# A change to a kernel

A Trainium2 kernel in Tile. Each change is traced through the code before it is run; then its result is given, and at the end why.

## The inputs

The reference program's inputs, by name, type and shape:

~~~text
x: float32 [4, 192, 128, 128]
L0_conv_w_qkv: float32 [768, 192, 1, 1]
L0_conv_w_dw: float32 [768, 1, 3, 3]
L0_conv_w_proj: float32 [192, 192, 1, 1]
L0_conv_w_fc1: float32 [12, 192, 1, 1]
L0_conv_b_fc1: float32 [12]
L0_conv_w_fc2: float32 [192, 12, 1, 1]
L0_conv_b_fc2: float32 [192]
L0_conv_temperature: float32 [8, 1, 1]
L1_conv_pos_w: float32 [192, 1, 3, 3]
L1_conv_pos_b: float32 [192]
L1_conv_qkv_w: float32 [576, 192]
L1_conv_proj_w: float32 [192, 192]
~~~

## The kernel

This version passes the check below. Parts that the changes do not touch are left out, as marked.

~~~python
from contextlib import ExitStack
import concourse.bass as bass
import concourse.tile as tile
from concourse import mybir
from concourse._compat import with_exitstack
F32 = mybir.dt.float32
BF16 = mybir.dt.bfloat16
AF = mybir.ActivationFunctionType
ALU = mybir.AluOpType
AX = mybir.AxisListType
B, C, H, W = 4, 192, 128, 128
HEADS0 = 8
CH0 = C // HEADS0
# ... lines 14 to 16 left out
G = 64
NG = 3
RB = 4
NB = H // RB
PX = RB * W
RING = 12
RING_V = 16
SPARE = 3
# ... lines 25 to 29 left out
STRIP = 32
ENGINES = "PE DVE POOL ACT SP DMA".split()
class Schedule:
# ... lines 33 to 36 left out
    def add(self, engine, rank, cost, run, after=(), shape=None, latency=LATENCY):
        op = dict(engine=engine, rank=rank, cost=cost, run=run, shape=shape, latency=latency, seq=len(self.ops))
        op.update(after=list(after), first=[], users=[], issued=[])
        self.ops.append(op)
        return op
    def hold(self, pool, bufs, first, last):
        self.pools.setdefault((pool, bufs), []).append((first, last))
    def order(self):
        import heapq
        for (_, bufs), held in self.pools.items():
            held.sort(key=lambda h: (h[0]["rank"], h[0]["seq"]))
            for i, (first, _) in enumerate(held):
                if i >= bufs:
                    first["after"] += held[i - bufs][1]
                if i and held[i - 1][0] is not first:
                    first["first"].append(held[i - 1][0])
        for op in self.ops:
            op["left"] = len(op["after"]) + len(op["first"])
            for o in op["after"]:
                o["users"].append(op)
            for o in op["first"]:
                o["issued"].append(op)
# ... lines 59 to 61 left out
        for op in self.ops:
            if not op["left"]:
                heapq.heappush(events, (0.0, op["seq"]))
        def release(op, now):
            op["left"] -= 1
            op["ready"] = max(op.get("ready", 0.0), now)
            if not op["left"]:
                heapq.heappush(events, (op["ready"], op["seq"]))
        while events:
            now = events[0][0]
            while events and events[0][0] <= now:
                seq = heapq.heappop(events)[1]
                if seq >= 0:
                    ready[self.ops[seq]["engine"]].append(self.ops[seq])
            for engine, ops in ready.items():
# ... lines 77 to 85 left out
                out.append(op)
# ... lines 87 to 93 left out
def runs(n, dy, size, reflect):
    p, i = divmod(n, NB)
    out = []
    for o in range(RB):
# ... lines 98 to 102 left out
        at = (p * H + r) % size
# ... lines 104 to 108 left out
        out.append([at, 1, o])
# ... lines 110 to 117 left out
    def tile(self, shape, dtype, tag, name):
        at = self.given * self.width % self.whole.shape[1]
        self.given += 1
        return self.whole[:, at : at + self.width]
class Stage:
    def __init__(self, ctx, tc, prefix, sbuf, psum, pools={}, change=(0.13, 0.05)):
        self.nc, self.bufs = tc.nc, {**sbuf, **psum}
        self.schedule, self.tiles, self.written, self.readers = Schedule(*change), {}, {}, {}
        self.pools = dict(pools)
        for n, k in self.bufs.items():
# ... lines 128 to 130 left out
            self.pools[n] = ctx.enter_context(tc.tile_pool(name=prefix + n, bufs=k, **space))
    def hold(self, tag, first, *last):
        self.schedule.hold(tag, self.bufs[tag], first, list(last))
    def tile(self, tag, key, shape=(128, PX), dtype=F32):
        t = self.tiles[key] = self.pools[tag].tile(list(shape), dtype, tag=tag, name="_".join(map(str, key)))
        return t
# ... lines 137 to 139 left out
    def read(self, kind, m, n, dy, op):
        for b in reached(n, dy):
            if b // NB == n // NB:
                op["after"] += self.written[kind, m, b]
                self.readers.setdefault((kind, m, b), []).append(op)
    def repeat(self, ring, kind, m, n, size, rank=None):
# ... lines 146 to 148 left out
        after = self.written[kind, m, n] + self.readers.get((kind, m, n - size // RB), [])
        rank = after[0]["rank"] + 0.01 if rank is None else rank
        self.written[kind, m, n].append(self.schedule.add("ACT", rank, 0.55, (run,), after))
    def run(self, tc):
        with tc.manual_schedule():
# ... lines 154 to 158 left out
FULL, COLS, ROWS, QUADS, QUARTERS = "128x128", "128x64", "64x128", "128x32", "64x64"
HALVES = [slice(0, G), slice(G, 128)]
EXTRA = 2 * B * CH0 + B
SM = EXTRA + B * 2 * CH0
# ... lines 163 to 274 left out
def channel_attention_then_dilated_attention(ctx: ExitStack, tc: tile.TileContext, d, out: bass.AP):
    nc = tc.nc
    x = d["x"]
    const = ctx.enter_context(tc.tile_pool(name="const", bufs=1))
    dram = ctx.enter_context(tc.tile_pool(name="dram", bufs=1, space=bass.MemoryType.DRAM))
# ... lines 280 to 283 left out
    mix1, mix2, biases = [], [], []
    for b in range(B):
        mix1.append(const.tile([128, C], F32, tag=f"mix1{b}", name=f"mix1{b}"))
        mix2.append(const.tile([128, C], F32, tag=f"mix2{b}", name=f"mix2{b}"))
    for p in range(B // 2):
        biases.append(const.tile([128, NG], F32, tag=f"bias{p}", name=f"bias{p}"))
    qk_dram = dram.tile([H, 2 * C, B, W], F32, tag="qk_dram", name="qk_dram")
    v_dram = dram.tile([B // 2, 128, H, 2, W], F32, tag="v_dram", name="v_dram")
    v2_dram = dram.tile([B, G, H, W], F32, tag="v2_dram", name="v2_dram")
    wts2, xv_p = (ctx.enter_context(tc.tile_pool(name=n, bufs=1)) for n in ("p2w", "p2xv"))
    lent = xv_p.tile([128, XV * PX], F32, tag="lent", name="lent")
    with ExitStack() as early:
        band_p, u_p = (early.enter_context(tc.tile_pool(name=n, bufs=k)) for n, k in (("pab", 1), ("pau", 2)))
        gate_w = early.enter_context(tc.tile_pool(name="p1g", bufs=1))
        gate_p = early.enter_context(tc.tile_pool(name="p1s", bufs=2))
        sums = []
        for p in range(B // 2):
# ... lines 301 to 304 left out
            sums.append((xsum, xcol, xrow))
# ... lines 306 to 308 left out
        def load_mix(b):
            nc.sync.dma_start(mix2[b][0:G], d["wp2"])
        loads = [(load_later, n, gate_w) for n in GATE] + [(load_later, n, wts2) for n in SECOND]
        loads += [(load_mix, b) for b in range(B)]
        project(tc, x, load, loads, sums, qk_dram, v_dram, v2_dram)
        gates = [
            lambda ps, p=p: gate_bias(nc, gate_p, ps, p, *sums[p], *(later[n] for n in GATE), biases[p])
            for p in range(B // 2)
        ]
        channel_attention(tc, d, load, qk_dram, mix1, mix2, band_p, u_p, gate_p, lent, gates)
        w2 = {n: later[n] for n in SECOND}
    second_pass(tc, x, w2, Slices(lent, PX), mix1, mix2, biases, v_dram, v2_dram, out)
def project(tc, x, load, other_loads, sums, qk_dram, v_dram, v2_dram):
    nc = tc.nc
    with ExitStack() as ctx:
        wts = ctx.enter_context(tc.tile_pool(name="p1w", bufs=1))
        wx, wx2, dwv = (load(wts, n) for n in ("wx", "wx2", "dwv"))
        stage = Stage(ctx, tc, "p1", dict(xt=4, xs=2, us=6, v=3, v2=3, side=3, ring=1), dict(pu=6, pa=1), change=(0.2, 3.9276))
# ... lines 327 to 329 left out
        ring.append(rings.tile([128, RING + SPARE, W + 2], F32, tag="ring2", name="ring2"))
        for r in ring:
            nc.gpsimd.memset(r[:, :, 0 : W + 2 : W + 1], 0.0)
        plan_projection(nc, stage, x, wx, wx2, dwv, vboth, ring, sums, qk_dram, v_dram, v2_dram)
        for i, run in enumerate(other_loads):
            stage.schedule.add("SP", 8 + i, 0.5, run)
        stage.run(tc)
def plan_projection(nc, stage, x, wx, wx2, dwv, vboth, ring, sums, qk_dram, v_dram, v2_dram):
    add, hold, tile_of, tiles = stage.schedule.add, stage.hold, stage.tile, stage.tiles
# ... lines 339 to 343 left out
    def loads(n):
# ... lines 345 to 347 left out
        for im in range(2):
            nc.sync.dma_start(t[HALVES[im], 2, :], flat(x[im0 + im, 128:C, rows, :]))
        if n % 2:
            other = tile_of("xs", ("xs", n))
            for im in range(2):
                nc.sync.dma_start(other[HALVES[1 - im]], flat(x[im0 + im, 128:C, rows, :]))
    def first_half(n, mt):
        for im in range(2):
# ... lines 356 to 358 left out
        for im in range(2):
            w = wx2[HALVES[im], mt * 128 : (mt + 1) * 128]
            mm(tiles["pu", n, mt, im], w, tiles["xt", n][HALVES[im], 2, :], start=False, stop=True)
    def shared_pair(n):
        for e in range(2):
            to = tile_of("pu", ("pu", n + e, 3, 2))
            of = tiles["xs", n + 1] if e else tiles["xt", n][:, 2, :]
            for im in range(2):
                half = HALVES[(im + e) % 2]
                mm(to[HALVES[im]], wx2[half, 2 * C + 128 :], of[half], start=True, stop=False)
    def shared_tile(n):
        for im in range(2):
            to = tiles["pu", n, 3, 2][HALVES[im]]
            mm(to, wx[:, 2 * C + 128 :], tiles["xt", n][:, im, :], start=False, stop=True)
    def qk_evict(n, mt, im):
        us = tiles.get(("us", n, mt)) or tile_of("us", ("us", n, mt), (128, RB, 2, W))
        nc.scalar.copy(us[:, :, im, :], rows3(tiles.pop(("pu", n, mt, im))))
    def qk_store(n, mt):
        im0, rows = place(n)
        nc.sync.dma_start(
            qk_dram[rows, mt * 128 : (mt + 1) * 128, im0 : im0 + 2, :].rearrange("h c b w -> c h (b w)"),
            tiles.pop(("us", n, mt)).rearrange("p h b w -> p h (b w)"),
        )
    def v_evict(n, m):
        at = n * RB % RING
        nc.scalar.copy(ring[m][:, at : at + RB, 1 : W + 1], rows3(tiles.pop(("pu", n, 3, m))))
    by_row = lambda a: a.rearrange("p r b w -> p (r b) w")
    def centre(n, shared):
        at = n * RB % RING
# ... lines 388 to 392 left out
        nc.scalar.activation(to, of, AF.Copy, scale=dwv[:, 2 if shared else 0, 4:5])
# ... lines 394 to 396 left out
        for at, length, o in runs(n, t // 3 - 1, RING, False):
# ... lines 398 to 407 left out
        for at, length, o in runs(n, t // 3 - 1, RING, False):
# ... lines 409 to 414 left out
    def side_sum(n, t):
        v, z = rows3(tiles["v", n, True]), rows3(tiles.pop(("side", n, t)))
# ... lines 417 to 419 left out
    def v_store(n, shared):
        im0, rows = place(n)
        t = tiles.pop(("v", n, shared))
# ... lines 423 to 426 left out
        for im in range(2):
            nc.sync.dma_start(flat(v2_dram[im0 + im, :, rows, :]), t[HALVES[im], :])
    def totals(n):
        p, i = divmod(n, NB)
        nc.vector.tensor_reduce(sums[p][0][:, :, i : i + 1], tiles["xt", n], AX.X, ALU.add)
    def edges(n, k):
        p, i = divmod(n, NB)
        nc.gpsimd.tensor_copy(
            sums[p][1][:, k, :, i * RB : (i + 1) * RB].rearrange("p c r -> p r c"),
            rows3(tiles["xt", n][:, k, :])[:, :, 0 : W : W - 1],
        )
    def edge_row(n, to, of):
        nc.vector.tensor_reduce(sums[n // NB][2][:, :, to : to + 1], tiles["xt", n][:, :, of : of + W], AX.X, ALU.add)
    def at(name, n, k=0):
        first, step = PLACES1.get(name) or PLACES1[f"{name}_{n % 2}"]
        return n + first + step * k
    load_ops, pairs = {}, {}
    def plan_products(n):
        if n % 2 == 0:
            for m in (n, n + 1):
                load_ops[m] = add("SP", at("loads", m), 0.5, (loads, m), latency=6.0)
            two = [load_ops[n], load_ops[n + 1]]
            pairs[n] = pairs[n + 1] = add("PE", at("shared_pair", n), 0.86, (shared_pair, n), two, QUARTERS)
# ... lines 450 to 453 left out
        for mt in range(4):
# ... lines 455 to 457 left out
            a = add("PE", at(f"first_half{kind}", n), 1.72, (first, *args), [load_op], FULL)
            b = add("PE", at(f"second_half{kind}", n), 0.86, (second, *args), [a], ROWS)
# ... lines 460 to 465 left out
            hold("us", evs[0], add("SP", at(f"qkst{mt}", n), 0.3, (qk_store, n, mt), evs, latency=5.0))
            evs[1]["first"].append(evs[0])
        last = add("PE", at("shared1", n), 0.86, (shared_tile, n), [shared], COLS)
        users.append(last)
# ... lines 470 to 474 left out
        users.append(add("DVE", at("totals", n), 1.65, (totals, n), [load_op]))
        users += [add("POOL", at("edges", n, k), 0.2, (edges, n, k), [load_op]) for k in range(3)]
        if n % NB == 0:
            users.append(add("DVE", at("edge_row", n), 0.5, (edge_row, n, 2, 0), [load_op]))
        if n % NB == NB - 1:
            users.append(add("DVE", at("edge_row", n), 0.5, (edge_row, n, 0, PX - W), [load_op]))
        hold("xt", load_op, *users)
    def first_half_v(n):
        for im in range(2):
            pu = tile_of("pu", ("pu", n, 3, im))
            mm(pu, wx[:, 2 * C : 2 * C + 128], tiles["xt", n][:, im, :], start=True, stop=False)
    def second_half_v(n):
        for im in range(2):
            w = wx2[HALVES[im], 2 * C : 2 * C + 128]
            mm(tiles["pu", n, 3, im], w, tiles["xt", n][HALVES[im], 2, :], start=False, stop=True)
    def plan_conv(n):
        prev = first = add("ACT", at("centre0", n), 1.1, (centre, n, False), latency=0.3)
        for j, t in enumerate(AROUND):
# ... lines 493 to 498 left out
        store = add("SP", at("vst0", n), 0.3, (v_store, n, False), [prev], latency=5.0)
# ... lines 500 to 502 left out
        for j, t in enumerate(AROUND):
# ... lines 504 to 507 left out
        store = add("SP", at("vst1", n), 0.3, (v_store, n, True), [prev], latency=5.0)
# ... lines 509 to 514 left out
def gate_bias(nc, st, ps_g, p, xsum, xcol, xrow, wl, wl2, dwl, fc1T, bfc1, fc2T, bfc2, wprojI, wprojT, bias):
# ... lines 516 to 518 left out
    sums = lambda name: ps_g.tile([128, SM], F32, tag="sm", name=name)
# ... lines 520 to 524 left out
    cut = small([128, 3, 3, 2], "cut")
    nc.vector.tensor_sub(reach[:, :, :, 1], tot.unsqueeze(2).to_broadcast([128, 3, 3]), xrow)
    for e, c in enumerate((1, 0)):
        nc.vector.tensor_copy(cut[:, :, :, e], col[:, :, c : c + 1].to_broadcast([128, 3, 3]))
        nc.vector.tensor_sub(cut[:, :, 0, e], cut[:, :, 0, e], xcol[:, :, c, H - 1])
        nc.vector.tensor_sub(cut[:, :, 2, e], cut[:, :, 2, e], xcol[:, :, c, 0])
        nc.vector.tensor_sub(reach[:, :, :, 2 * e], reach[:, :, :, 1], cut[:, :, :, e])
    yield
    taps = lambda a: a.rearrange("p y x -> p (y x)")
    lt = small([HALF, 2, 2, NT], "lt")
    for im in range(2):
        half = slice(im * G, (im + 1) * G)
        pl = sums(f"pl{p}_{im}")[:HALF, : 2 * NT].rearrange("p (m t) -> p m t", m=2)
        for m in range(2):
            cols = slice(m * HALF, (m + 1) * HALF)
            nc.tensor.matmul(pl[:, m, :], wl[:, cols], taps(reach[:, im]), start=True, stop=False)
            nc.tensor.matmul(pl[:, m, :], wl2[half, cols], taps(reach[half, 2]), start=False, stop=True)
        nc.vector.tensor_mul(lt[:, :, im, :], pl, dwl)
    pool = small([HALF, 2, 2], "pool")
    nc.vector.reduce_sum(pool, lt, axis=AX.X)
    nc.vector.tensor_scalar_mul(pool, pool, 1.0 / NPX)
    yield
    pf = sums(f"pf{p}")[:RED, :2]
    for s in range(2):
        nc.tensor.matmul(pf, fc1T[:, s, :], pool[:, s, :], start=s == 0, stop=s == 1)
    hid = small([RED, 2], "hid")
    nc.vector.tensor_scalar(hid, pf, bfc1, 0.0, ALU.add, ALU.max)
    yield
    pf2 = sums(f"pf2{p}")[:HALF, :4].rearrange("p (m b) -> p m b", m=2)
    for m in range(2):
        nc.tensor.matmul(pf2[:, m, :], fc2T[:, m * HALF : (m + 1) * HALF], hid, start=True, stop=True)
    gate, sig = small([HALF, 2, 2], "gate"), small([HALF, 2, 2], "sig")
    nc.vector.tensor_add(gate, pf2, bfc2.unsqueeze(2).to_broadcast([HALF, 2, 2]))
    nc.scalar.activation(sig, gate, AF.Sigmoid)
    nc.vector.tensor_mul(gate, gate, sig)
    yield
    pb = sums(f"pb{p}")[:, :NG]
    for im in range(2):
        half = slice(im * G, (im + 1) * G)
        for to, cols in ((pb[:, im : im + 1], slice(0, 128)), (pb[half, 2:3], slice(128, C))):
            for s in range(2):
                nc.tensor.matmul(to, wprojI[:, s, cols], gate[:, s, im : im + 1], start=s == 0, stop=s == 1)
    nc.vector.tensor_copy(bias, pb)
def channel_attention(tc, d, load, qk_dram, mix1, mix2, band_p, u_p, gate_p, lent, gates):
    nc = tc.nc
    with ExitStack() as ctx:
        q_p = ctx.enter_context(tc.tile_pool(name="paq", bufs=1))
# ... lines 572 to 578 stand in the diff
        ps_s = ctx.enter_context(tc.tile_pool(name="paps", bufs=1, space=bass.MemoryType.PSUM))
        bands = [band_p.tile([128, 4, 2, 3, STRIP], F32, tag=f"band{k}", name=f"band{k}") for k in range(2)]
        for band in bands:
            nc.gpsimd.memset(band, 0.0)
        part = fin.tile([128, B * CH0], F32, tag="part", name="part")
        nc.gpsimd.memset(part, 0.0)
        logits = fin.tile([CH0, B, 2, CH0], F32, tag="logits", name="logits")
        nq = fin.tile([CH0, B, 2], F32, tag="nq", name="nq")
# ... lines 587 to 593 stand in the diff
                few.rearrange("p e c x m -> p e (c x m)"),
# ... lines 595 to 602 stand in the diff
            for e in range(4):
                first = c0 + e * (CH0 // 4)
                for r in range(4):
                    to = (r + e) % 4 * STRIP
                    nc.sync.dma_start(
# ... lines 608 to 624 stand in the diff
                at = slice((r + e) % 4 * STRIP, (r + e) % 4 * STRIP + STRIP)
                nc.tensor.matmul(
                    pc[r * STRIP : (r + 1) * STRIP, :, to],
                    band[at, e, c, dx, :],
                    u[at, e, c, :].rearrange("p (b w) -> p b w", w=W)[:, :, of],
                    start=dx == 1,
                    stop=dx == 2,
                )
        def evicted(full, stats, ch, pc):
            nc.scalar.copy(full[:, :, :, ch, :], pc.rearrange("p b (v w) -> p b v w", w=2))
            for b in range(B):
                nc.vector.bn_stats(stats[:, b, ch, :], full[:, b, :, ch, :])
        def squares(hd, which, stats):
            flat = stats.rearrange("p b c s -> p (b c) s")
            sq = st.tile([128, B, CH0], F32, tag=f"sq{which}", name=f"sq{which}_{hd}")
            sqf = sq.rearrange("p b c -> p (b c)")
            nc.vector.tensor_mul(flat[:, :, 1:5:3], flat[:, :, 1:5:3], flat[:, :, 1:5:3])
            nc.vector.tensor_add(sqf, flat[:, :, 1], flat[:, :, 4])
            nc.vector.tensor_scalar_mul(sqf, sqf, float(W // 2))
            nc.vector.tensor_add(sqf, sqf, flat[:, :, 2])
            nc.vector.tensor_add(sqf, sqf, flat[:, :, 5])
            return sq
        def cut_taps(hd):
# ... lines 648 to 660 stand in the diff
            return u
        def cut_convolved(hd, edges, us, taps):
            pcut = {edge: ps_c.tile([128, B, W], F32, tag="pc", name=f"pcut{hd}_{edge}") for edge in edges}
            for dx in (1, 0, 2):
                to, of = shifted(dx)
                for edge in edges:
                    for which in range(2):
                        for h in range(2):
                            rows = slice(h * G, h * G + 2 * CH0)
                            at = (2 * which + (h + edge) % 2) * STRIP
                            nc.tensor.matmul(
                                pcut[edge][at : at + STRIP, :, to],
                                taps[rows, which, dx, :],
                                us[edge][rows, which].rearrange("p (b w) -> p b w", w=W)[:, :, of],
                                start=dx == 1,
                                stop=dx == 2,
                            )
            return pcut
        def cut_kept(hd, edge, pcut):
            s_cut = cut_p.tile([128, B, W], F32, tag="s_cut", name=f"s_cut{hd}_{edge}")
            nc.scalar.copy(s_cut, pcut[edge])
            return s_cut
        def cut_turned(hd, edge, s_cut):
            turned = ps_c.tile([128, B, 128], F32, tag="pc", name=f"turned{hd}_{edge}")
            for b in range(B):
                nc.tensor.transpose(turned[:, b, :], s_cut[:, b, :], ident)
            cut = cut_p.tile([128, B, 2, 2 * CH0], F32, tag=f"cut{edge}", name=f"cutT{hd}_{edge}")
            of = turned.rearrange("p b (k h c) -> p (b k) h c", k=2, h=2)[:, :, :, :CH0]
            nc.scalar.copy(
                cut.rearrange("p b k (h c) -> p (b k) h c", h=2), of[:, :, ::-1, :] if edge % 2 else of
            )
            return cut
        def cut_squares(hd, edge, cut, sums):
            square = st.tile([128, B, 2, 2 * CH0], F32, tag="square", name=f"square{hd}_{edge}")
            nc.vector.tensor_mul(square, cut, cut)
            for which, sq in enumerate(sums):
                for r in range(2):
                    mine = square[:, :, which].rearrange("p b (h r c) -> p b h r c", h=2, r=2)[:, :, :, r, :]
                    halves = sq.rearrange("p b (h c) -> p b h c", h=2)
                    nc.vector.tensor_add(halves, halves, mine)
# ... lines 701 to 715 stand in the diff
                        for im in range(B):
                            for edge, cut in enumerate(cuts):
                                nc.tensor.matmul(
                                    extra[:, im, :], cut[:, im, 0], cut[:, im, 1], start=edge == 0, stop=edge == 2
                                )
                    for e in range(2):
                        pair = lambda a: a[:, b, 2 * v + e].rearrange("p c w -> p (c w)")
                        nc.tensor.matmul(
                            gram[e * G : e * G + two, b, :], pair(q), pair(k), start=v == 0, stop=v == W // 4 - 1
                        )
# ... lines 726 to 733 stand in the diff
            other = st.tile([two, B, CH0], F32, tag="other", name=f"other{hd}")
            for r, to in enumerate((own, other)):
                pick_row = same_row[:, r : r + 1].unsqueeze(1).to_broadcast([two, B, CH0])
                mine = extra.rearrange("p b (h r c) -> p b h r c", h=2, r=2)[:, :, :, r, :]
                by_half = lambda a: a.rearrange("p b (h c) -> p b h c", h=2)
                nc.vector.tensor_mul(by_half(to), mine, by_half(pick_row))
            nc.vector.tensor_add(own, own, other)
            kept = st.tile([128, B, CH0, 2], F32, tag="kept", name=f"kept{hd}")
            for e in range(2):
                rows = slice(e * G, e * G + two)
                nc.vector.tensor_mul(
                    kept[rows],
                    gram[rows].rearrange("p b (c w) -> p b c w", w=2),
                    same[rows].unsqueeze(1).unsqueeze(1).to_broadcast([two, B, CH0, 2]),
                )
                nc.vector.reduce_sum(part[rows], kept[rows].rearrange("p b c w -> p (b c) w"), axis=AX.X)
            sm = sums[:CH0]
            nc.tensor.matmul(
                sm[:, B * CH0 : 2 * B * CH0], ones[:, :CH0], sk.rearrange("p b c -> p (b c)"), start=True, stop=True
            )
            for b in range(B):
                nc.tensor.matmul(
                    sm[:, 2 * B * CH0 + b : 2 * B * CH0 + b + 1], sq[:, b, :], ones[:, :1], start=True, stop=True
                )
            nc.tensor.matmul(sm[:, : B * CH0], fold, part, start=True, stop=False)
            nc.tensor.matmul(
                sm[:, : B * CH0], fold_rows, own.rearrange("p b c -> p (b c)"), start=False, stop=True
            )
            by_image = lambda a: a.rearrange("p (b c) -> p b c", b=B)
            nc.vector.tensor_copy(logits[:, :, hd % 2, :], by_image(sm[:, : B * CH0]))
            nc.vector.tensor_copy(nk[:, :, hd % 2, :], by_image(sm[:, B * CH0 : 2 * B * CH0]))
            nc.vector.tensor_copy(nq[:, :, hd % 2], sm[:, 2 * B * CH0 : EXTRA])
        def finish(hd):
            rows, norm_q, norm_k = logits[:, :, hd % 2, :], nq[:, :, hd % 2], nk[:, :, hd % 2, :]
            wide = lambda a: a.unsqueeze(2).to_broadcast([CH0, B, CH0])
            for a in (norm_q, norm_k):
                nc.scalar.activation(a, a, AF.Sqrt)
            yield
            for a in (norm_q, norm_k):
                nc.vector.tensor_scalar_max(a, a, 1e-12)
                nc.vector.reciprocal(a, a)
            nc.vector.tensor_mul(norm_q, norm_q, tempr[:, hd : hd + 1].to_broadcast([CH0, B]))
            nc.vector.tensor_mul(rows, rows, norm_k)
            nc.vector.tensor_mul(rows, rows, wide(norm_q))
            top, tot = (fin.tile([CH0, B], F32, tag=t, name=f"{t}{hd}") for t in ("top", "tot"))
            nc.vector.tensor_reduce(top, rows, AX.X, ALU.max)
            nc.vector.tensor_sub(rows, rows, wide(top))
            nc.scalar.activation(rows, rows, AF.Exp)
            yield
# ... lines 783 to 809 stand in the diff
                try:
                    return next(pending[0])
                except StopIteration:
                    pending.pop(0)
        def head(hd):
            fulls, stats = [], []
            for which, pool in enumerate((q_p, k_p)):
# ... lines 817 to 836 stand in the diff
                    sums.append(squares(hd, which, stats[which]))
            products(hd, fulls[0], sums[0], fulls[1], sums[1], us, taps)
            pending.append(finish(hd))
# ... lines 840 to 853 stand in the diff
        pool = lambda name, bufs, **kw: ctx.enter_context(tc.tile_pool(name=name, bufs=bufs, **kw))
        stage = Stage(
            ctx,
            tc,
            "p2",
            dict(
                xv=XV, y=3, y2=3, prod=4, middle=2, side=1, moved=1, term=4, acc=4, o=3, s_sb=1, e=2, mx=2, sm=2, e_sb=2,
            ),
            dict(pc=2, ex=2, q=1, pa=1, sc=1),
            dict(xv=xv_p),
            (0.12, 1.6704),
        )
        add, hold, tile_of, tiles = stage.schedule.add, stage.hold, stage.tile, stage.tiles
        fill, read, repeat, written = stage.fill, stage.read, stage.repeat, stage.written
        rings = pool("p2r", 1)
        wp1, wq1, wq2, wkv, wkv2, wo, wo2, posw, posb, pick, order, spread = (w2[n] for n in SECOND)
        nc.vector.tensor_scalar_add(posw[:, :, 4], posw[:, :, 4], 1.0)
        def ring_of(name, rows, width):
            return rings.tile([128, rows + SPARE, width], F32, tag=name, name=name)
        hboth = rings.tile([128, RING + SPARE, 2, W + 2], F32, tag="hboth", name="hboth")
        hring = [hboth[:, :, 0], hboth[:, :, 1], ring_of("hring2", RING, W + 2)]
        kring = [ring_of(f"kring{g}", RING, W + 2 * g + 2) for g in range(NG)]
        vring = [ring_of(f"vring{g}", RING_V, W + 2 * g + 2) for g in range(NG)]
        for r in hring:
            nc.gpsimd.memset(r[:, :, 0 : W + 2 : W + 1], 0.0)
        def at(name, n, k=0):
            first, step = PLACES[name]
            return n + first + step * k
        mm = nc.tensor.matmul
        def loads(n, j, im):
# ... lines 884 to 891 left out
            for e, of in enumerate((x[2 * p + im, 128:C], v2_dram[2 * p + im])):
                nc.sync.dma_start(t[HALVES[e]], flat(of[:, rows, :]))
        def h_product(n, m, j):
            p = n // NB
            ps = tile_of("pc", ("ph", n, m)) if j == 0 else tiles["ph", n, m]
            for im in range(2):
                if m < 2 and m != im:
                    continue
                w = (wp1, mix1[2 * p + im], mix2[2 * p + im])[j]
                to, cols = (ps, slice(0, 128)) if m < 2 else (ps[HALVES[im]], slice(128, C))
                mm(to, w[:, cols], tiles["xv", n, j, im], start=j == 0, stop=j == 2)
        def h_evict(n, m):
            at = n * RB % RING
            nc.scalar.activation(
                hring[m][:, at : at + RB, 1 : W + 1],
                rows3(tiles.pop(("ph", n, m))),
# ... lines 908 to 910 left out
        def plan_h(n):
            loaded = [
                [add("SP", at("loads", n, j), 0.1, (loads, n, j, im), latency=6.0) for im in range(2)]
                for j in range(3)
            ]
            used = [[[], []] for _ in range(3)]
            for m in range(3):
                us, shape = (0.86, FULL) if m < 2 else (0.96, COLS)
                ops = [add("PE", at(f"h_product{m}", n, j), us, (h_product, n, m, j), shape=shape) for j in range(3)]
                for j, op in enumerate(ops):
                    op["after"] += ops[j - 1 : j] if j else []
                    for im in range(2):
                        if m in (im, 2):
                            op["after"].append(loaded[j][im])
                            used[j][im].append(op)
# ... lines 926 to 928 left out
                hold("pc", ops[0], ev)
            for j in range(3):
                for im in range(2):
                    hold("xv", loaded[j][im], *used[j][im])
# ... lines 933 to 979 left out
        def side_rows(n, ty):
            reach = runs(n, ty - 1, RING, False)
            px = slice(reach[0][2] * W, (reach[-1][2] + reach[-1][1]) * W)
            nc.gpsimd.dma_start(
                tiles["side", n, 1][:, :, px], tiles.pop(("side", n, ty))[:, :, px], accum_op=ALU.add
            )
        def side_sum(n, tx):
# ... lines 987 to 992 left out
            nc.gpsimd.tensor_add(y, y, tiles.pop(("side", n, 1))[:, 2, :])
        def summed_by_transfer(rank, us, run, after):
            issue = add("POOL", rank, 0.9, run, after)
            return add("DMA", rank + 0.01, us, (lambda: None,), [issue], latency=2.0)
        def plan_conv(n):
# ... lines 998 to 1000 left out
            for j, t in enumerate(SUMMED):
# ... lines 1002 to 1005 left out
            two, mvs = prev, []
            for k, t in enumerate(MOVED):
                mvs.append(add("ACT", at("moved", n, k), 1.15, (moved, n, k, t), mvs[-1:]))
# ... lines 1009 to 1011 left out
            both = summed_by_transfer(at("moved_sum1", n), 4.0, (moved_sum, n, 1), [both, two])
            hold("moved", mvs[0], both)
            firsts, sums = {}, []
            for j, ty in enumerate((1, 0, 2)):
                for tx in range(3):
                    sd = add("ACT", at(f"side{ty}", n, tx), 0.72, (side, n, ty, tx), firsts.get(ty, [])[-1:])
                    read("h", 2, n, ty - 1, sd)
                    firsts.setdefault(ty, []).append(sd)
                if j:
                    after = [firsts[1][-1], firsts[ty][-1], *sums[-1:]]
                    sums.append(summed_by_transfer(at(f"side_rows{ty}", n), 5.8, (side_rows, n, ty), after))
                    hold("side", firsts[ty][0], sums[-1])
            for tx in (1, 2):
                sums.append(add("POOL", at(f"side_sum{tx}", n), 1.26, (side_sum, n, tx), sums[-1:]))
            hold("middle", firsts[1][0], sums[-1])
            return [sums[-2], two, both, [both, sums[-1]]]
        def kv_product(n, pair, j):
            w = wkv[:, pair, :]
            for im in range(2):
                key = ("pkv", n, pair, im)
                if j == 0:
                    mm(rows3(tile_of("pc", key)), w, tiles["y", n, im], start=True, stop=False)
                else:
                    half = HALVES[im]
                    mm(tiles[key], wkv2[half, pair, :], tiles["y", n, 2][half], start=False, stop=True)
# ... lines 1037 to 1040 left out
        def kv_evict(n, pair, im, e, kind, g):
            _, _, rows, pad = ring_rows(n, kind, g)
            nc.scalar.copy(rows[HALVES[im], :, pad : pad + W], rows3(tiles["pkv", n, pair, im])[HALVES[e]])
        def reflect(n, kind, g):
            _, _, rows, pad = ring_rows(n, kind, g)
# ... lines 1046 to 1048 left out
        def plan_kv(n, y):
            used = []
            for pair in (0, 1, 2):
                a = add("PE", at(f"kv{pair}", n), 1.72, (kv_product, n, pair, 0), [y[2]], FULL)
                b = add("PE", at(f"kv{pair}", n, 1), 0.86, (kv_product, n, pair, 1), [a] + y[3], ROWS)
# ... lines 1054 to 1056 left out
                for im in range(2):
                    for e, (kind, g) in enumerate(groups):
                        u = at(f"kvev{pair}", n, im)
                        ev = add("ACT", u, 0.56, (kv_evict, n, pair, im, e, kind, g), [b])
                        evs[e].append(ev)
                    hold("pc", a, *(ops[-1] for ops in evs))
                for e, (kind, g) in enumerate(groups):
                    ring, size, _, _ = ring_rows(n, kind, g)
# ... lines 1065 to 1071 left out
        def windows(ring, size, n, g, t):
            dil = g + 1
            dy, dx = (t // 3 - 1) * dil, (t % 3) * dil
            for at, length, o in runs(n, dy, size, True):
                yield ring[g][:, at : at + length, dx : dx + W], slice(o * W, (o + length) * W)
# ... lines 1077 to 1104 left out
        def plan_scores(n, y):
            prods, used, picks = [], [], []
            for g in range(NG):
                a = add("PE", at(f"query{g}", n), 1.0, (query, n, g, 0), [y[2]], COLS)
                b = add("PE", at(f"query{g}", n, 1), 0.86, (query, n, g, 1), [a] + y[3], FULL)
                used += [a, b]
                mine = []
                for ty in range(3):
                    op = add("DVE", at(f"prod{g}", n, ty), 1.67, (prod, n, g, ty), [b])
                    read("k", g, n, (ty - 1) * (g + 1), op)
                    mine.append(op)
                hold("q", a, *mine)
                prods += mine
            for row in range(7):
                of = prods[4 * row // 3 : min(4 * row + 3, NG * NT - 1) // 3 + 1]
                op = add("PE", at(f"pick{row % 2 * (row < 6)}", n, row // 2), 0.86, (pick_sums, n, row), of, QUADS)
                op["after"] += picks[-1:]
                picks.append(op)
            for k, op in enumerate(prods):
# ... lines 1124 to 1134 left out
        def evicted_scores(n):
            nc.scalar.copy(tile_of("s_sb", ("s_sb", n)), tiles.pop(("sc", n)))
        def by_pixel(n):
            s_sb = tiles.pop(("s_sb", n))
# ... lines 1139 to 1144 left out
        def below(n):
            e = tile_of("e", ("e", n), (128, RB, NS))
            nc.vector.tensor_sub(by_tap(e), by_tap(tiles.pop(("st", n))), wide(tiles.pop(("mx", n))))
        def exponential(n):
            nc.scalar.activation(tiles["e", n], tiles["e", n], AF.Exp, scale=HD1**-0.5)
        def total(n):
            sm = tile_of("sm", ("sm", n), (128, nh, 4))
            nc.vector.reduce_sum(sm, over(tiles["e", n]), axis=AX.X)
            nc.vector.reciprocal(sm, sm)
        def divide(n):
            e = tiles["e", n]
            nc.gpsimd.tensor_mul(by_tap(e), by_tap(e), wide(tiles.pop(("sm", n))))
# ... lines 1157 to 1163 left out
        def part2(n):
            nc.gpsimd.tensor_sub(part(n, 2), whole(tiles.pop(("e", n))), part(n, 1))
# ... lines 1166 to 1168 left out
        def plan_softmax(n, picks):
            chain = [picks[-1]]
            def then(engine, us, run, shape=None):
                op = add(engine, at(run.__name__, n), us, (run, n), chain[-1:], shape)
                chain.append(op)
# ... lines 1174 to 1176 left out
            st = then("PE", 0.9, by_pixel, FULL)
# ... lines 1178 to 1183 left out
            sm = then("DVE", 1.35, total)
            dv = then("POOL", 0.95, divide)
            hold("sm", sm, dv)
# ... lines 1187 to 1191 left out
            w = then("SP", 0.3, weights)
# ... lines 1193 to 1198 left out
        def term(n, g, t):
            ex = tiles.pop(("ex", n, g, t))
# ... lines 1201 to 1203 left out
        def term_sum(n, g, t):
            nc.gpsimd.tensor_add(tiles["acc", n, g], tiles["acc", n, g], tiles.pop(("term", n, g, t)))
        def out_product(n, m, g):
            if g == 0:
                for e in range(2 - m):
                    tile_of("pc", ("po", n, m, e))
# ... lines 1210 to 1213 left out
            for im in range(2):
                half = HALVES[im]
                mm(tiles["po", n, 0, im], wo[half, g, :], acc[half], start=g == 0, stop=g == NG - 1)
        def out_evict(n, m, e):
            nc.scalar.copy(tile_of("o", ("o", n, m, e)), tiles.pop(("po", n, m, e)))
        def store(n, m, e):
            p, i = divmod(n, NB)
            rows = slice(i * RB, (i + 1) * RB)
            o = tiles.pop(("o", n, m, e))
# ... lines 1223 to 1225 left out
            for im in range(2):
                nc.sync.dma_start(out[2 * p + im, 128:C, rows, :].rearrange("c h w -> c (h w)"), o[HALVES[im], :])
        def plan_mixed(n, w):
            sums, spreads = [], []
            for g in range(NG):
                exs, prev = [], None
                for t in range(NT):
                    k = NT * g + t
                    exs.append(add("PE", at("expand", n, k), 0.22, (expand, n, g, t), [w], FULL))
# ... lines 1235 to 1243 left out
                sums.append((first, prev))
            hold("e_sb", w, *spreads)
            used = []
            for m in range(2):
                ops = []
                for g in range(NG):
                    after = [sums[g][1]] + ops[-1:]
                    u = at(f"out{m}", n, g)
                    ops.append(add("PE", u, 0.86, (out_product, n, m, g), after, FULL if m else ROWS))
                used += ops
                for e in range(2 - m):
                    ev = add("ACT", at(f"outev{m}", n, e), 0.58, (out_evict, n, m, e), ops[-1:])
                    hold("pc", ops[0], ev)
                    st = add("SP", at(f"store{m}", n, e), 0.3, (store, n, m, e), [ev], latency=5.0)
                    hold("o", ev, st)
            for g in range(NG):
                hold("acc", sums[g][0], *[op for op in used if op])
        ys = {}
        reads = {}
        for n in range(2 * NB + 2):
# ... lines 1264 to 1269 left out
            if n >= 2:
                b = n - 2
                used, picks = plan_scores(b, ys[b])
                first, two, _, _ = ys.pop(b)
                hold("y", two, *(reads[b] + used))
                hold("y2", first, *(reads.pop(b) + used))
                plan_mixed(b, plan_softmax(b, picks))
        stage.run(tc)
def _shapes_only():
    import numpy as np
    f = np.float32
    eye = np.eye(C, dtype=f).reshape(2, HALF, C).transpose(1, 0, 2)
# ... lines 1282 to 1295 left out
        "same": np.tile(np.eye(2, dtype=f), (G, 1)),
# ... lines 1297 to 1306 left out
def _laid_out(inputs):
# ... lines 1308 to 1310 left out
    dw = a["L0_conv_w_dw"][:, 0].reshape(4 * C, NT)
    wproj = a["L0_conv_w_proj"][:, :, 0, 0]
    w1 = a["L1_conv_qkv_w"]
    def halves(w):
# ... lines 1315 to 1321 left out
        for im in range(2):
            z[im, :, :, im] = w.reshape(G, n, G)
        return z.reshape(128, n, 128)
    q1, k1, v1 = w1.T[:, :C], w1.T[:, C : 2 * C], w1.T[:, 2 * C :]
    kv1 = np.concatenate([k1[:, :128], v1[:, :128], k1[:, 128:], v1[:, 128:]], axis=1).reshape(C, 3, 128)
# ... lines 1327 to 1330 left out
    bands = np.zeros((STRIP, 2 * C, 3, STRIP), dw.dtype)
    taps = dw[: 2 * C].reshape(2 * C, 3, 3)
    cuttaps = np.zeros((2, 4, CH0 // 2, HEADS0, 2, 3, 2, CH0 // 2), dw.dtype)
    by_head = taps.reshape(2, HEADS0, 2, CH0 // 2, 3, 3)
    for dy in range(3):
        o = np.arange(max(0, 1 - dy), min(STRIP, STRIP + 1 - dy))
        bands[o + dy - 1, :, :, o] = taps[:, dy, :]
# ... lines 1338 to 1341 left out
    wx = wq[: 3 * C].T
    out = {
# ... lines 1344 to 1346 left out
        "bands": bands,
        "cuttaps": np.pad(
            cuttaps.reshape(2, 2 * CH0, HEADS0, 2, 3, CH0), ((0, 0), (0, G - 2 * CH0), (0, 0), (0, 0), (0, 0), (0, STRIP - CH0))
        ).reshape(128, HEADS0, 2, 3, STRIP),
        "wl": wq[3 * C :].T[:128],
        "wl2": rest(wq[3 * C :].T),
        "dwl": halves(dw[3 * C :]),
        "wprojT": halves(wproj.T),
        "fc1T": halves(a["L0_conv_w_fc1"][:, :, 0, 0].T),
# ... lines 1356 to 1358 left out
        "temp": np.broadcast_to(a["L0_conv_temperature"].reshape(1, HEADS0), (CH0, HEADS0)),
        "wph": wproj.T.reshape(HEADS0, CH0, C).transpose(1, 0, 2),
        "dwv": by_tile(dw[2 * C : 3 * C]),
        "wp1": wproj.T[:128],
        "wp2": wproj.T[128:],
        "posw": by_tile(a["L1_conv_pos_w"].reshape(C, NT)),
        "posb": by_tile(a["L1_conv_pos_b"].reshape(C, 1))[:, :, 0],
# ... lines 1366 to 1374 left out
def build(arrays):
# ... lines 1376 to 1381 left out
    out = nc.dram_tensor("out_0", (B, C, H, W), F32, kind="ExternalOutput").ap()
# ... lines 1383 to 1391 left out
~~~

## The check

Each version is built for the chip and then run in the instruction-level simulator with its race detector on. The run must end, and the outputs must be finite and agree with the reference within bounds. A version can fail by a data race, a semaphore race, a deadlock, NaN or inf, wrong values, a read of memory that it has not written, or a refusal by the build. The simulator fills memory that was never written with NaN and refuses most reads of bytes that still belong to an earlier tile. Tile gives a tile its slot at its first write; tiles of one tag take their slots in the order in which the code first writes them, while other ready work may be reordered; a deadlock over slots is found when the kernel is built. The race detector takes semaphore waits and drains, with what follows from them, as order. Queue order serves between TensorE's matmuls and transposes, except in the row-tile case below; on another engine it does not order a compute instruction's write after an earlier compute instruction's read, whatever the distance. It also counts as data races, when nothing orders them, two engines on one PSUM bank and 32-partition quadrant, reads included; two matmuls from different row tiles of one tiling mode into one bank and quadrant; and two Pool instructions in which different Q7 cores both read or both write the same 16 partitions, the cores being counted from each operand's start partition. A wait on an engine's compute instruction covers its earlier compute instructions. Most reads of SBUF or PSUM bytes last written under another tensor's name are refused, padding included.

## Change 1, to the kernel above

~~~diff
--- before.py
+++ after.py
@@ -572,7 +572,7 @@
         k_p = ctx.enter_context(tc.tile_pool(name="pak", bufs=1))
         wts = ctx.enter_context(tc.tile_pool(name="paw", bufs=1))
         cut_p = ctx.enter_context(tc.tile_pool(name="pac", bufs=1))
-        few_p = ctx.enter_context(tc.tile_pool(name="pax", bufs=2))
+        few_p = ctx.enter_context(tc.tile_pool(name="pax", bufs=1))
         st = ctx.enter_context(tc.tile_pool(name="pas", bufs=1))
         fin = ctx.enter_context(tc.tile_pool(name="paf", bufs=1))
         ps_c = ctx.enter_context(tc.tile_pool(name="papc", bufs=7, space=bass.MemoryType.PSUM))
@@ -587,7 +587,10 @@
         nk = fin.tile([CH0, B, 2, CH0], F32, tag="nk", name="nk")
         def shifted(dx):
             return slice(max(0, 1 - dx), min(W, W + 1 - dx)), slice(max(0, dx - 1), min(W, W + dx - 1))
-        def loaded(hd, which, j):
+        def load_rows(t):
+            if t >= 6 * HEADS0:
+                return
+            hd, which, j = t // 6, t // 3 % 2, t % 3 * 2
             c0 = which * C + hd * CH0 + j
             few = few_p.tile([STRIP, 4, 2, 3, STRIP], F32, tag="few", name=f"few{which}_{hd}_{j}")
             nc.sync.dma_start(
@@ -595,8 +598,7 @@
                 d["bands"][:, which * C + hd * CH0 : which * C + (hd + 1) * CH0]
                 .rearrange("p (e c) x m -> p e (c x m)", e=4)[:, :, j * 3 * STRIP : (j + 2) * 3 * STRIP],
             )
-            turn = 3 * (2 * hd + which) + j // 2
-            if turn % 3 == 0:
+            if t % 3 == 0:
                 u = lent.rearrange("p (e c w) -> p e c w", e=4, c=2)
             else:
                 u = u_p.tile([128, 4, 2, B * W], F32, tag="u", name=f"u{which}_{hd}_{j}")
@@ -608,17 +610,17 @@
                         u[to : to + STRIP, e].rearrange("p c w -> p (c w)"),
                         qk_dram[r * STRIP : (r + 1) * STRIP, first : first + 2].rearrange("h c b w -> h (c b w)"),
                     )
-            if hd and len(bands) == 2:
+            if t == 8:
                 for k in range(2):
                     bands.append(gate_p.tile([128, 4, 2, 3, STRIP], F32, tag="xcol", name=f"band{2 + k}"))
                     nc.gpsimd.memset(bands[-1], 0.0)
-            band = bands[turn % len(bands)]
+            band = bands[t % len(bands)]
             for i in range(4):
                 group = slice(i * STRIP, (i + 1) * STRIP)
                 nc.gpsimd.tensor_copy(band[group, :, :, :, 1 : STRIP - 1], few[:, :, :, :, 1 : STRIP - 1])
                 for e, m in ((i, 0), ((i + 1) % 4, STRIP - 1)):
                     nc.gpsimd.tensor_copy(band[group, e, :, :, m : m + 1], few[:, e, :, :, m : m + 1])
-            return band, u
+            sources[t] = band, u
         def convolve(band, u, e, c, pc, dx):
             to, of = shifted(dx)
             for r in range(4):
@@ -648,13 +650,13 @@
             taps = cut_p.tile([128, 2, 3, STRIP], F32, tag="taps", name=f"cuttaps{hd}")
             nc.sync.dma_start(taps, d["cuttaps"][:, hd])
             return taps
-        def cut_loaded(hd, edge, queue):
-            u = cut_p.tile([128, 2, B * W], F32, tag=f"u{edge % 2}", name=f"cut{hd}_{edge}")
+        def cut_loaded(hd, edge):
+            u = cut_p.tile([128, 2, B * W], F32, tag=f"u{edge}", name=f"cut{hd}_{edge}")
             first = (edge + 1) * STRIP - 2
             for which in range(2):
                 for h in range(2):
                     c0 = which * C + hd * CH0 + h * (CH0 // 2)
-                    queue.dma_start(
+                    nc.sync.dma_start(
                         u[h * G : h * G + 2 * CH0, which],
                         qk_dram[first : first + 4, c0 : c0 + CH0 // 2].rearrange("r c b w -> r c (b w)"),
                     )
@@ -701,15 +703,12 @@
         def products(hd, q, sq, k, sk, us, taps):
             gram = ps_c.tile([128, B, W], F32, tag="pc", name=f"gram{hd}")[:, :, : 2 * CH0]
             cuts, two = [], 2 * CH0
-            pcut = cut_convolved(hd, (0, 1), us, taps)
-            us[2] = cut_loaded(hd, 2, nc.scalar)
+            pcut = {**cut_convolved(hd, (0, 1), us, taps), **cut_convolved(hd, (2,), us, taps)}
             s_cut = cut_kept(hd, 0, pcut)
             for b in range(B):
                 for v in range(W // 4):
-                    if v == W // 8 and b < 2 and mixes:
-                        next(mixes[0], None)
-                        if b:
-                            mixes.pop()
+                    if (b, v) == (1, W // 8) and mixes:
+                        mixes.pop()()
                     if (b, v) == (3, W // 8):
                         sums = ps_s.tile([128, SM], F32, tag="sm", name=f"sm{hd}")
                         extra = sums[:two, EXTRA:].rearrange("p (b c) -> p b c", b=B)
@@ -726,8 +725,6 @@
                 if b < 3:
                     cuts.append(cut_turned(hd, b, s_cut))
                     cut_squares(hd, b, cuts[b], (sq, sk))
-                if b == 0:
-                    pcut.update(cut_convolved(hd, (2,), us, taps))
                 if b < 2:
                     s_cut = cut_kept(hd, b + 1, pcut)
             own = st.tile([two, B, CH0], F32, tag="own", name=f"own{hd}")
@@ -783,27 +780,23 @@
             nc.vector.reduce_sum(tot, rows, axis=AX.X)
             nc.vector.reciprocal(tot, tot)
             nc.vector.tensor_mul(rows, rows, wide(tot))
-            mixes.append(mix(hd))
-            next(mixes[-1])
+            mixes.append(lambda: mix(hd))
         def mix(hd):
             low = min(max(128 - hd * CH0, 0), CH0)
-            wph = fin.tile([CH0, C], F32, tag="wph", name=f"wph{hd}")
-            nc.scalar.dma_start(wph, d["wph"][:, hd, :])
-            yield
-            for b in range(0, B, 2):
+            halves = [ps_c.tile([128, B, W], F32, tag="pc", name=f"pm{hd}_{b}") for b in range(0, B, 2)]
+            for b, half in enumerate(halves):
+                two = half.rearrange("p b w -> p (b w)")[:CH0, : 2 * C].rearrange("p (h o) -> p h o", h=2)
+                for e in range(2):
+                    nc.tensor.matmul(two[:, e, :], logits[:, 2 * b + e, hd % 2, :], wph[hd], start=True, stop=True)
                 mixed = fin.tile([CH0, 2, C], F32, tag="mixed", name=f"mixed{hd}_{b}")
-                pm = ps_s.tile([128, SM], F32, tag="sm", name=f"pm{hd}_{b}")
-                two = pm[:CH0, : 2 * C].rearrange("p (h o) -> p h o", h=2)
-                for e in range(2):
-                    nc.tensor.matmul(two[:, e, :], logits[:, b + e, hd % 2, :], wph, start=True, stop=True)
                 nc.vector.tensor_copy(mixed, two)
                 for e in range(2):
+                    im = 2 * b + e
                     if low:
-                        nc.scalar.dma_start(mix1[b + e][hd * CH0 : hd * CH0 + low], mixed[:low, e, :])
+                        nc.gpsimd.dma_start(mix1[im][hd * CH0 : hd * CH0 + low], mixed[:low, e, :])
                     if low < CH0:
                         at = G + hd * CH0 + low - 128
-                        nc.scalar.dma_start(mix2[b + e][at : at + CH0 - low], mixed[low:, e, :])
-                yield
+                        nc.gpsimd.dma_start(mix2[im][at : at + CH0 - low], mixed[low:, e, :])
         pending, mixes = [gate(ps_s) for gate in gates], []
         def step():
             while pending:
@@ -817,20 +810,22 @@
                 fulls.append(pool.tile([128, B, W // 2, CH0, 2], F32, tag="conv", name=f"conv{which}_{hd}"))
                 stats.append(st.tile([128, B, CH0, 6], F32, tag=f"stats{which}", name=f"stats{which}_{hd}"))
             order = sorted((0.75 * n + k, n, dx) for n in range(2 * CH0) for k, dx in enumerate((1, 0, 2)))
-            sources, pcs, sums = {}, {}, []
+            pcs, sums = {}, []
             for _, n, dx in order:
                 which, j, e = n // CH0, n % CH0 // 4, n % 4
                 if dx == 1:
-                    if n % 8 == 0:
-                        sources[n // 8] = loaded(hd, which, j)
-                    if n == 40:
-                        taps = cut_taps(hd)
-                        us = {edge: cut_loaded(hd, edge, nc.sync) for edge in range(2)}
                     pcs[n] = ps_c.tile([128, B, W], F32, tag="pc", name=f"pc{hd}_{n}")
-                convolve(*sources[n // 8], e, j % 2, pcs[n], dx)
+                convolve(*sources[6 * hd + n // 8], e, j % 2, pcs[n], dx)
                 if dx != 2:
                     continue
                 evicted(fulls[which], stats[which], e * (CH0 // 4) + j, pcs.pop(n))
+                if n % 8 == 7:
+                    load_rows(6 * hd + n // 8 + 3)
+                if n == 15:
+                    taps = cut_taps(hd)
+                    us = {edge: cut_loaded(hd, edge) for edge in range(3)}
+                    wph[hd] = fin.tile([CH0, C], F32, tag="wph", name=f"wph{hd}")
+                    nc.sync.dma_start(wph[hd], d["wph"][:, hd, :])
                 if n % 4 == 3:
                     step()
                 if n % CH0 == CH0 - 1:
@@ -840,14 +835,16 @@
         same, same_row, fold, fold_rows, ones, ident, tempr = (
             load(wts, n) for n in "same same_row fold fold_rows ones ident temp".split()
         )
-        with tc.manual_schedule(engines={mybir.EngineType.PE}):
+        sources, wph = {}, {}
+        with tc.manual_schedule(engines={mybir.EngineType.PE, mybir.EngineType.SP}):
+            for t in range(3):
+                load_rows(t)
             for hd in range(HEADS0):
                 head(hd)
             while pending:
                 step()
             for left in mixes:
-                for _ in left:
-                    pass
+                left()
 def second_pass(tc, x, w2, xv_p, mix1, mix2, biases, v_dram, v2_dram, out):
     nc = tc.nc
     with ExitStack() as ctx:
~~~

### Trace

1. The hunks in order.
 - Hunk 1: `few_p` goes from 2 buffers to 1 (tag `few`, 4·2·3·32·4 = 3072 bytes a partition).
 - Hunk 2: `loaded(hd, which, j)` becomes `load_rows(t)`, with t from 0 to 47.
 - Hunk 3: `turn` becomes `t`, which chooses `lent` or a `u` tile.
 - Hunk 4: bands 2 and 3 now appear at `t == 8`, the band is `bands[t % len(bands)]`, and the result goes to `sources[t]`.
 - Hunk 5: the cut loads go to `nc.sync`, and the tag is `u{edge}`, three tags instead of two.
 - Hunk 6: all three cut convolutions are written at the start of `products`, and the mix is called once at `(b, v) == (1, W // 8)`.
 - Hunk 7: the late `pcut.update` is dropped.
 - Hunk 8: `finish` stores a lambda; `mix` takes two `pc` tiles instead of `sm`, reads `wph[hd]`, and stores through `nc.gpsimd`.
 - Hunk 9: `load_rows` runs three turns ahead; the `wph` load moves into `head` at `n == 15`.
 - Hunk 10: SP joins PE under `manual_schedule`; three turns are loaded up front, and left-over mixes are called at the end.

2. Indices of `load_rows`: `hd, which, j = t // 6, t // 3 % 2, t % 3 * 2`. t=0 gives (0,0,0), t=5 gives (0,1,4), t=47 gives (7,1,4). The old turn was 3(2hd+which)+j//2, the same number. The consumer reads `sources[6 * hd + n // 8]`: n=0 reads 0, and n=47 in head 7 reads 47. The up-front loop makes 0, 1, 2, and the end of turn t makes t+3, so every entry exists before use. At n=47 of head 7 the argument is 50 and the function returns. This closes.

3. `u` and `lent` slots: t=0 uses `lent`, t=1 and 2 the two `u` slots, t=3 `lent`, t=4 the slot of t=1. `load_rows(4)` is written when n=15 has its `dx == 2` matmul. Sort keys are 0.75n+k, so at n=15's last key, 13.25, n=16 and 17 have begun, which read turn 2, and every n up to 15 is done. The data side of the lookahead closes: a slot is refilled only after its readers were written.

4. Is `few` with one buffer a block on an ordered SP queue? `few` of t+1 waits for the Pool copies of t, which wait for earlier readers of the band. The readers of a band that stand before the copies stand earlier in PE order too. For t=0, 1, 2 the bands have no readers yet. No cycle comes from `few` alone.

5. Do the bands hold three turns of lookahead? `bands` has two entries until t=8. `load_rows(0)` writes band 0, `load_rows(1)` band 1, and `load_rows(2)` writes `bands[2 % 2]`, band 0 again, all before `head(0)`. `sources[0]` and `sources[2]` name the same tile. The copies `band[group, :, :, :, 1 : STRIP - 1]` and the edge copies cover the same band entries in each turn, so turn 0's convolutions use the taps of j=4 and 5 instead of j=0 and 1. The tracker sees ordered writes followed by reads, hence no race. The weights are wrong.
 The same follows at `load_rows(3)`, which overwrites band 1 when n=8 and 9 have only begun. At t=8, `bands[8 % 4]` is band 0, which still holds turn 6 unread. From t=9 there are four bands: `load_rows(9)` overwrites turn 7 in band 1, while later turns are spaced correctly (t=12 reuses band 0 after turn 9). Heads 0 and 1 would give finite wrong logits. This is one fault, provided the run gets that far.

6. Bands 2 and 3 use the `xcol` tag of `gate_p`, 2 buffers. They are made in `load_rows(8)`, at n=47 of head 0, after 11 calls of `step`. The printed part of a gate has four yields, so the second gate's `xcol` reads come in about the fifth step. Even with another yield in the omitted lines they are well before the eleventh. No cycle is found here.

7. Cut tiles: `u0`, `u1`, `u2` and `taps` in `cut_p`, one buffer each. Those of head hd are loaded at n=15 of head hd; the last readers of head hd−1 stand in `products(hd-1)`, already written. This closes. The space change is +4096 for `u2` and −3072 for `few`, +1024 bytes; the total cannot be formed from the printed lines.

8. `wph`: `wph[hd] = fin.tile([CH0, C], F32, tag="wph", ...)` with `fin` of `bufs=1`. The load `nc.sync.dma_start(wph[hd], d["wph"][:, hd, :])` stands at n=15 of head hd. When is the previous tile read for the last time? By `wph[hd]` inside `mix`, called from `mixes.pop()()` in `products` or at the end.
 - Head 0: `wph[0]` is loaded at n=15. The gates use the steps. At the end `pending.append(finish(0))`.
 - Head 1: step at n=3 runs `finish(0)` to its first yield, n=7 to the second, and n=11 reaches `mixes.append(lambda: mix(hd))`. The lambda is not run there. `mixes.pop()()` stands in `products(1, ...)`, after n=47.
 - Head 1, n=15: `wph[1]` is first written by an SP DMA, while the matmuls that read `wph[0]` are still to come, after n=47.
 The one slot of tag `wph` is freed only when all accessors of `wph[0]` are done. So the DMA of `wph[1]` must wait for the `mix(0)` matmuls in `products(1)`.

9. Can SP pass over that wait? Hunk 10 puts SP in the manual schedule, so SP keeps written order. At n=15 in head 1, `load_rows(6 + 1 + 3)` = turn 10 has just been issued; then come taps, cuts, and `wph[1]`. The next SP item is `load_rows(11)`, written at n=23. Turn 11 holds n=40 to 47 of head 1, whose convolutions read `u` and band of turn 11. PE is also in written order, and these convolutions stand before `products(1)` and its `mix(0)` matmuls. The cycle is: `wph[1]` DMA → `mix(0)` matmuls → convolutions of n=40..47 → `load_rows(11)` DMAs on SP → `wph[1]` DMA. The old code loaded `wph` inside `mix` on the scalar queue, with its reads next to it, so no such cycle stood there.

10. Could the cycle be avoided by an earlier mix? The only calls are in `products` and after all heads. In head 0 `mixes` is empty. An earlier step cannot run it, since `finish` only appends. The cycle therefore exists on every schedule that respects the two written orders.

11. Remaining places. `mix` takes two `pc` tiles while `gram`, the remaining cut tiles and `turned` tiles are live: at b=1 that is `gram`, `pcut` 2 and perhaps recently evicted ones, within 7. `two` is 384 floats on 24 partitions, 1536 bytes, one bank. The pool-queue DMAs write SBUF from SBUF, legal. `logits[:, 2 * b + e, ...]` with b from `enumerate` gives images 0..3. These close.

12. Two faults stand: the overwritten bands (wrong values at run time) and the `wph` slot cycle. The cycle is certain, and a slot deadlock is found when the kernel is built, before any value is computed. The forecast is a deadlock over the single `wph` slot in head 1, with wrong logits behind it.

Verdict before the run: it deadlocks (chance of passing: 2 in 100).

### Result

The version deadlocked.

~~~text
DeadlockException: Deadlock detected!
Tile wph1_8369 (needed by I-8370, InstDMACopy from kernel.py::828) is waiting for a slot of tag 'wph' of pool 'paf' (bufs=1); all of that tag's slots are held by wph0_6819.
If the tiles on a line above must be live at the same time, raise bufs= for their tag or give some of them another tag.
  line 1386, in kernel: nc = build(arrays)
  line 1380, in build: with tile.TileContext(nc) as tc:
~~~

## Trying a fix

Steps 8 to 10: wph1_8369 is the load at n == 15 of head 1, I-8370 its SP DMA at kernel.py::828, and wph0_6819 holds the one paf slot until mix(0). The load moves behind `products`. Step 5: band filling moves one `load_rows` call later.

~~~diff
--- before.py
+++ after.py
@@ -589,4 +589,6 @@
             return slice(max(0, 1 - dx), min(W, W + 1 - dx)), slice(max(0, dx - 1), min(W, W + dx - 1))
         def load_rows(t):
+            if 0 < t <= 6 * HEADS0:
+                fill_band(t - 1)
             if t >= 6 * HEADS0:
                 return
@@ -611,4 +613,7 @@
                         qk_dram[r * STRIP : (r + 1) * STRIP, first : first + 2].rearrange("h c b w -> h (c b w)"),
                     )
+            sources[t] = few, u
+        def fill_band(t):
+            few, u = sources[t]
             if t == 8:
                 for k in range(2):
@@ -825,6 +830,4 @@
                     taps = cut_taps(hd)
                     us = {edge: cut_loaded(hd, edge) for edge in range(3)}
-                    wph[hd] = fin.tile([CH0, C], F32, tag="wph", name=f"wph{hd}")
-                    nc.sync.dma_start(wph[hd], d["wph"][:, hd, :])
                 if n % 4 == 3:
                     step()
@@ -832,4 +835,6 @@
                     sums.append(squares(hd, which, stats[which]))
             products(hd, fulls[0], sums[0], fulls[1], sums[1], us, taps)
+            wph[hd] = fin.tile([CH0, C], F32, tag="wph", name=f"wph{hd}")
+            nc.sync.dma_start(wph[hd], d["wph"][:, hd, :])
             pending.append(finish(hd))
         same, same_row, fold, fold_rows, ones, ident, tempr = (
~~~

Each wph load now follows the previous mix in written order. The call after turn t fills the band of t+2, whose old readers are turn t, then loads t+3; the single few slot is free by then. Turn 47 is filled by load_rows(48), and the switch to four bands at 8 overwrites only finished turns. No space is added. The unseen space total, with the change's own 1024 bytes, and some hidden PSUM or queue fault remain the risks. Chance of passing: 80 in 100.

The patched version passed the check.

The run confirms the patch as a whole: it cures the slot cycle, though no chip ran it. The later band filling was not run alone. It gives up the `wph` load at n=15 and fills bands two turns ahead, not three; rows are still loaded three ahead. "whose old readers are turn t" is false from the band of turn 10: turns 10 and 11 open new bands, and turn 12 reuses turn 8's.

## Why change 1 failed

The deciding rule, from the code: on a queue kept in written order, a load that needs a slot must not stand ahead of work which that slot's release depends on. Before the change `mix` issued the load on `nc.scalar`, outside the manual schedule, when the previous mix was already written. For the bands: a tile shared by two turns may be refilled only after the earlier turn's last reader is written.

On a chip. The build stops while the instructions are being ordered, so no program exists and nothing reaches a chip.

The trace in hindsight. Steps 8 and 9 decided it. One clause of step 9 is false: the old load of `wph` did not have "its reads next to it". `next(mixes[-1])` in `finish` issued it, for every head but the last in the next head (at n=11, if the gates are done by then), and its reads stood in `products`, after n=47; by then `mix` of the head before was already written, so its slot wait closed no cycle.

Step 5's second fault follows from the code; the failing version stopped in the build, and the patched version mends both faults at once. Step 6 rested on left-out lines of the gate, and step 7 could form no space total; the patched version, which adds no tile, passed with the change's own 1024 bytes.

To carry over. When a load moves to an earlier place, on a queue kept in written order, find the last reader of the tile whose slot it takes. Check that nothing this reader needs, directly or through the order of another queue, is queued behind the load.
